# A change to a kernel

A Trainium2 kernel in raw Bass. Each change is traced through the code before it is run; then its result is given, and at the end why.

## The inputs

From the reference program:

~~~python
kernel_name = 'mk_xattn_ffn_d1_seqx_r4_3cdfb0'
~~~

The reference program's inputs, by name, type and shape:

~~~text
x: float32 [128, 128, 256]
ctx_1024: float32 [128, 128, 256]
L0_xattn_Wq: float32 [256, 256]
L0_xattn_bq: float32 [256]
L0_xattn_Wk: float32 [256, 256]
L0_xattn_bk: float32 [256]
L0_xattn_Wv: float32 [256, 256]
L0_xattn_bv: float32 [256]
L0_xattn_Wo: float32 [256, 256]
L0_xattn_bo: float32 [256]
L0_ffn_W1: float32 [256, 128]
L0_ffn_b1: float32 [128]
L0_ffn_W2: float32 [128, 8]
L0_ffn_b2: float32 [8]
L0_ffn_expert_W: float32 [8, 256, 256]
L0_ffn_expert_b: float32 [8, 256]
~~~

## The kernel

This version passes the check below. Parts that the changes do not touch are left out, as marked.

~~~python
import concourse.bass as bass
from concourse import mybir
from contextlib import ExitStack
F32 = mybir.dt.float32
F32R = mybir.dt.float32r
BF16 = mybir.dt.bfloat16
U32 = mybir.dt.uint32
I32 = mybir.dt.int32
ALU = mybir.AluOpType
ACT = mybir.ActivationFunctionType
def build(nc, x, ctx, wq, bq, wk, bk, wv, bv, wo, bo, w1, b1, w2, b2, we, be, out):
    TILES, P, D = x.shape
    KC = D // P
    E = we.shape[0]
    FF = w1.shape[1]
    C = 32
    NCH = P // C
    PAIRS = D // C
    HD = C // 2
    EPS = 1e-5
    TOKENS = TILES * P
    CAP = TOKENS + P
    SPARE = E * CAP
    ROW = D + 4
    MEAN, RSTD, TOKEN = D, D + 2, D + 3
    NOBODY = 1 << 20
    SLOTS = TILES + E
    STAGES = 5
    RING = 8
    WEIGHTS = 16 * (4 + E + 3 + 6)
    POOL_MADE = 18
    MADE = KC + 8
    FILL_STEPS = E + 4 + 3 * (E - 1) + 4
    with ExitStack() as stack:
        def sb(name, shape, dt=F32):
            return stack.enter_context(nc.sbuf_tensor(name, shape, dt))
        def bank(name):
            return stack.enter_context(nc.psum_tensor(name, [P, 512], F32))
        def sem(name):
            return stack.enter_context(nc.semaphore(name))
        buckets = nc.dram_tensor("buckets", (SPARE + P, ROW), F32, kind="Internal").ap()
        ident = sb("ident", [P, P])
        tri = sb("tri", [P, P])
        before = sb("before", [P, P], BF16)
        ones = sb("ones", [P, P], BF16)
# ... lines 46 to 56 left out
        bias_qkv = sb("bias_qkv", [P, 3 * D])
        bias_o = sb("bias_o", [P, D])
        bias_1 = sb("bias_1", [FF, 1])
        bias_2 = sb("bias_2", [P, E])
        stage_w = sb("stage_w", [P, KC, E, D])
        wqkv_hi = sb("wqkv_hi", [P, KC, 3 * D], F32R)
        wqkv_lo = sb("wqkv_lo", [P, KC, 3 * D], F32R)
# ... lines 64 to 73 left out
        w2_sb = sb("w2_sb", [FF, E])
        x_in = sb("x_in", [P, 2, D])
        ctx_in = sb("ctx_in", [P, 2, D])
        st1 = sb("st1", [P, 6])
        mv1 = sb("mv1", [P, 2])
# ... lines 79 to 81 left out
        xc_hi = sb("xc_hi", [P, 2 * D], F32R)
        xc_lo = sb("xc_lo", [P, 2 * D], F32R)
        qk = sb("qk", [P, 2 * D])
        v = sb("v", [P, 2, D])
        qk_exp = sb("qk_exp", [P, 2 * D])
        qk_pos = sb("qk_pos", [P, 2 * D])
        qkp = sb("qkp", [P, 2 * D])
        qkT = sb("qkT", [P, 2, PAIRS, C])
        qsel = sb("qsel", [P, 2, PAIRS, 2, C])
        state = sb("state", [P, PAIRS, C])
        scores = sb("scores", [P, PAIRS, 2, C])
# ... lines 93 to 101 left out
        attT_hi = sb("attT_hi", [P, D], F32R)
        attT_lo = sb("attT_lo", [P, D], F32R)
# ... lines 104 to 109 left out
        hT = sb("hT", [FF, P])
        logits = sb("logits", [P, E])
        top = sb("top", [P, 8])
        pick = sb("pick", [P, 8], U32)
        onehot = sb("onehot", [P, E], BF16)
        onehots = sb("onehots", [P, E], BF16)
        ranked = sb("ranked", [P, E])
        rank = sb("rank", [P, 1])
        place = sb("place", [P, 2], U32)
        count = sb("count", [P, E])
# ... lines 120 to 131 left out
        rows2 = sb("rows2", [P, RING, ROW])
# ... lines 133 to 135 left out
        sums = sb("sums", [P, RING, D])
        token = sb("token", [P, RING], U32)
        b_xc = bank("b_xc")
        b_q = bank("b_q")
        b_kv = bank("b_kv")
        b_sc = bank("b_sc")
        b_st = bank("b_st")
        b_y = bank("b_y")
        b_z = bank("b_z")
        b_o = bank("b_o")
        s_wld = sem("s_wld")
        s_cst = sem("s_cst")
# ... lines 148 to 155 left out
        s_mv1 = sem("s_mv1")
# ... lines 157 to 160 left out
        s_t1 = sem("s_t1")
        s_xch = sem("s_xch")
        s_xcl = sem("s_xcl")
        s_q = sem("s_q")
        s_kv = sem("s_kv")
        s_qb = sem("s_qb")
        s_kvb = sem("s_kvb")
        s_exp = sem("s_exp")
        s_qkp = sem("s_qkp")
        s_qkT = sem("s_qkT")
        s_qsel = sem("s_qsel")
        s_states = sem("s_states")
        s_sc = sem("s_sc")
        s_z = sem("s_z")
        s_state = sem("s_state")
        s_scores = sem("s_scores")
        s_zc = sem("s_zc")
        s_zinv = sem("s_zinv")
        s_zprod = sem("s_zprod")
        s_rz = sem("s_rz")
        s_o = sem("s_o")
# ... lines 182 to 186 left out
        s_ath = sem("s_ath")
        s_atl = sem("s_atl")
# ... lines 189 to 199 left out
        s_hT = sem("s_hT")
        s_lgp = sem("s_lgp")
        s_pick = sem("s_pick")
        s_hot = sem("s_hot")
        s_ranked = sem("s_ranked")
        s_rank = sem("s_rank")
        s_place = sem("s_place")
        s_hots = sem("s_hots")
        s_count = sem("s_count")
# ... lines 209 to 219 left out
        def n(t, per=1, k=0):
            i, d = t
            return 2 * per * i + per * d + k
        def half(t):
            i, d = t
            return i + d // 2
        def slot(t):
            return t[1] % 2
        def schedule(eng, step):
            def one(i, u, live):
                step(*((i, u - k) if live(k) else None for k in range(STAGES)))
            lead = STAGES + STAGES % 2
            for j in range(lead):
                one(j // 2, j % 2, lambda k: j - k >= 0)
            with eng.Fori(lead // 2, TILES // 2, 1) as i:
                for u in range(2):
                    one(i, u, lambda k: True)
            for j in range(TILES, TILES + STAGES - 1):
                one(j // 2, j % 2, lambda k: j - k < TILES)
        def tile_no(t):
            return 2 * t[0] + t[1] if isinstance(t[0], int) else TILES
        def of(dram, t):
            return dram.rearrange("(i u) p n -> i u p n", u=2)[bass.ds(half(t), 1), slot(t), :, :]\
                .rearrange("o p n -> (o p) n")
        def m(t, per=1, k=0):
            i, d = t
            return RING * per * i + per * d + k
        def turn(t):
            i, d = t
            return i + d // RING
        def slot_schedule(eng, step):
            for j in range(RING):
                step(*((0, j - k) if j - k >= 0 else None for k in range(3)))
            with eng.Fori(1, SLOTS // RING, 1) as i:
                for u in range(RING):
                    step(*((i, u - k) for k in range(3)))
            for j in range(SLOTS, SLOTS + 2):
                step(*((j // RING, j % RING - k) if j - k < SLOTS else None for k in range(3)))
        def slot_no_of(t):
            return RING * t[0] + t[1] if isinstance(t[0], int) else SLOTS
# ... lines 260 to 277 left out
            def step(norm, project, attend, merge, route):
                if norm:
                    if tile_no(norm) >= 2:
                        sp.wait_ge(s_xb, n(norm, k=-1))
                        sp.wait_ge(s_xn, n(norm, k=-1))
                    sp.dma_start(x_in[:, slot(norm), :], of(x, norm)).then_inc(s_x[slot(norm)], 16)
                    if tile_no(norm) >= 2:
                        sp.wait_ge(s_t1, n(norm, k=-1))
                    sp.dma_start(ctx_in[:, slot(norm), :], of(ctx, norm)).then_inc(s_ctx[slot(norm)], 16)
# ... lines 287 to 292 left out
            def slot_step(load, transpose, multiply):
                if load:
                    r = load[1] % RING
                    first_row = sp.value_load(row_of[0:1, bass.ds(m(load), 1)], min_val=0, max_val=SPARE)
                    if slot_no_of(load) >= RING:
                        sp.wait_ge(s_outs[r], 16 * turn(load))
                    sp.dma_start(rows2[:, r, :], buckets[bass.ds(first_row, P), :]).then_inc(s_rows2[r], 16)
            slot_schedule(sp, slot_step)
        @block.gpsimd
        def _(pool):
# ... lines 303 to 329 left out
            def step(norm, project, attend, merge, route):
                if norm:
                    pool.wait_ge(s_mv1, n(norm, k=1))
                    pool.tensor_tensor(ve1[:, :], mv1[:, 1:2], eps_col[:, :], ALU.add).then_inc(s_ve1, 1)
                    pool.wait_ge(s_ve1, n(norm, k=1))
                    pool.tensor_tensor(rstd1[:, :], ve1[:, :], neg_half[:, :], ALU.pow).then_inc(s_rstd1, 1)
                if attend:
                    pool.wait_ge(s_zinv, n(attend, k=1))
                    pool.tensor_tensor(z_prod[:, :], z[:, :], z_inv[:, :], ALU.mult).then_inc(s_zprod, 1)
                if project:
                    if tile_no(project) >= 2:
                        pool.wait_ge(s_x1s, n(project, k=-1))
                    pool.wait_ge(s_x[slot(project)], 16 * half(project) + 16)
                    pool.tensor_tensor(xb[:, slot(project), :], x_in[:, slot(project), :], bias_o[:, :],
                                       ALU.add).then_inc(s_xb, 1)
                if merge:
                    pool.wait_ge(s_mv2, n(merge, k=1))
                    pool.tensor_tensor(ve2[:, :], row[:, slot(merge), MEAN + 1:MEAN + 2], eps_col[:, :],
                                       ALU.add).then_inc(s_ve2, 1)
                    pool.wait_ge(s_ve2, n(merge, k=1))
                    pool.tensor_tensor(row[:, slot(merge), RSTD:RSTD + 1], ve2[:, :], neg_half[:, :],
                                       ALU.pow).then_inc(s_rstd2, 1)
                    pool.tensor_copy(row[:, slot(merge), TOKEN:TOKEN + 1].bitcast(U32),
                                     tokens[:, bass.ds(n(merge), 1)]).then_inc(s_token, 1)
                if route:
                    pool.wait_ge(s_place, n(route, k=1))
                    pool.wait_ge(s_token, n(route, k=1))
                    pool.tensor_tensor(onehots[:, :], onehots[:, :], onehot[:, :], ALU.add).then_inc(s_hots, 1)
                    pool.indirect_dma_start(buckets, bass.IndirectOffsetOnAxis(place[:, slot(route):slot(route) + 1], 0),
                                            row[:, slot(route), :], None).then_inc(s_bucket[slot(route)], 16)
                if attend:
                    pool.wait_ge(s_res, n(attend, k=1))
                    pool.wait_ge(s_rz, n(attend, k=1))
                    pool.tensor_tensor(att[:, :], res[:, :], rz[:, :], ALU.mult).then_inc(s_att, 1)
            schedule(pool, step)
            pool.wait_ge(s_count, 3)
            for e in range(E):
                pool.indirect_dma_start(buckets, bass.IndirectOffsetOnAxis(pad_place[:, e:e + 1], 0),
                                        pad_row[:, :], None).then_inc(s_pad, 16)
            def slot_step(load, transpose, multiply):
                if multiply:
                    pool.wait_ge(s_sums, m(multiply, k=1))
                    pool.wait_ge(s_tok2, m(multiply, k=1))
                if load:
                    r = load[1] % RING
                    pool.wait_ge(s_rows2[r], 16 * turn(load) + 16)
                    pool.tensor_tensor(token[:, r:r + 1], rows2[:, r, TOKEN:TOKEN + 1].bitcast(U32), zero_u[:, :],
                                       ALU.add).then_inc(s_tok2, 1)
                if multiply:
                    r = multiply[1] % RING
                    pool.indirect_dma_start(out.rearrange("t p n -> (t p) n"),
                                            bass.IndirectOffsetOnAxis(token[:, r:r + 1], 0), sums[:, r, :], None,
                                            bounds_check=TOKENS - 1, oob_is_err=False).then_inc(s_outs[r], 16)
            slot_schedule(pool, slot_step)
            for r in range(RING):
                pool.wait_ge(s_outs[r], 16 * (SLOTS // RING))
        @block.scalar
        def _(act):
            act.preload_act_table_set("natural_log_exp_and_others")
            act.wait_ge(s_wld, WEIGHTS)
            act.activation(wqkv_hi[:, :, :], stage_small[:, :, 0:3 * D], ACT.Copy).then_inc(s_hi, 1)
            act.activation(wo_hi[:, :, :], stage_small[:, :, 3 * D:4 * D], ACT.Copy).then_inc(s_hi, 1)
            act.activation(be_hi[:, :, :], stage_be[:, :, :], ACT.Copy).then_inc(s_hi, 1)
# ... lines 393 to 395 left out
            act.activation(ones_row[:, :], tri[0:1, :], ACT.Copy).then_inc(s_hi, 1)
            act.wait_ge(s_cst, MADE)
            def step(norm, project, attend, merge, route):
                if attend:
                    act.wait_ge(s_states, n(attend, k=1))
                    act.activation(state[C:2 * C, :, :], b_st[C:2 * C, 0:D].rearrange("p (a b) -> p a b", b=C),
                                   ACT.Copy).then_inc(s_state, 1)
                    act.activation(state[2 * C:P, :, :], b_st[2 * C:P, 0:D].rearrange("p (a b) -> p a b", b=C),
                                   ACT.Copy).then_inc(s_state, 1)
                    act.wait_ge(s_z, n(attend, k=1))
                    act.activation(z[:, :], b_z[:, 0:D], ACT.Copy).then_inc(s_zc, 1)
                    act.activation(z_ln[:, :], b_z[:, 0:D], ACT.Ln).then_inc(s_zc, 1)
                    act.wait_ge(s_zc, n(attend, 2, 2))
                    act.activation(z_inv[:, :], z_ln[:, :], ACT.Exp, scale=-1.0).then_inc(s_zinv, 1)
                if route:
                    act.wait_ge(s_x2T, n(route, k=1))
                    act.activation(x2_f[:, :], b_z[:, 0:D], ACT.Copy).then_inc(s_x2f, 1)
                if project:
                    act.wait_ge(s_qb, n(project, k=1))
                    act.wait_ge(s_kvb, n(project, 2, 1))
                    act.activation(qk_exp[:, :], qk[:, :], ACT.Exp).then_inc(s_exp, 1)
                if route:
                    act.wait_ge(s_hid, n(route, k=1))
                    act.activation(hT[:, :], b_o[0:FF, 0:P], ACT.Relu, bias=bias_1[:, :]).then_inc(s_hT, 1)
                if project:
                    act.activation(qk_pos[:, :], qk[:, :], ACT.Relu).then_inc(s_exp, 1)
                if merge:
                    act.wait_ge(s_attT, n(merge, k=1))
                    act.activation(attT_hi[:, :], b_sc[:, 0:D], ACT.Copy).then_inc(s_ath, 1)
                if norm:
                    act.wait_ge(s_t1, n(norm, k=1))
                    act.activation(xc_hi[:, :], b_xc[:, :], ACT.Copy).then_inc(s_xch, 1)
                if project:
                    act.wait_ge(s_qkT, n(project, k=1))
                    for h in range(2):
                        act.activation(qsel[:, slot(project), :, h, :], qkT[:, 0, :, :], ACT.Copy,
                                       scale=head_sel[:, h:h + 1]).then_inc(s_qsel, 1)
                if attend:
                    act.wait_ge(s_o, n(attend, k=1))
                    act.activation(res0[:, :, :],
                                   b_o[:, :].rearrange("p (a h b) -> p a h b", h=2, b=C)[:, :, 0, :],
                                   ACT.Copy, scale=head_sel[:, 0:1]).then_inc(s_res0, 1)
            schedule(act, step)
            def slot_step(load, transpose, multiply):
                if transpose:
                    act.wait_ge(s_x3T, m(transpose, k=1))
                    act.activation(x3_hi[:, transpose[1] % 2, :], (b_xc, b_sc)[transpose[1] % 2][:, 0:D],
                                   ACT.Copy).then_inc(s_x3h, 1)
            slot_schedule(act, slot_step)
        @block.vector
        def _(dve):
            dve.memset(head_sel[:, 0:1], 0.0).then_inc(s_cst, 1)
            dve.memset(head_sel[:, 1:2], 1.0).then_inc(s_cst, 1)
            dve.memset(one_e[:, :], 1.0).then_inc(s_cst, 1)
            dve.wait_ge(s_cst, 3)
            for c in range(NCH):
                dve.memset(head_sel[C * c:C * c + HD, 0:1], 1.0)
                last = dve.memset(head_sel[C * c:C * c + HD, 1:2], 0.0)
            last.then_inc(s_cst, 1)
            dve.wait_ge(s_const, POOL_MADE)
            for c in range(NCH):
                for h in range(2 * PAIRS):
                    last = dve.tensor_copy(chunk_mask[C * c:C * c + C, h, :], tri[C * c:C * c + C, C * c:C * c + C])
            last.then_inc(s_cst, 1)
            dve.wait_ge(s_hi, KC + 4)
            dve.tensor_tensor(wqkv_lo[:, :, :], stage_small[:, :, 0:3 * D], wqkv_hi[:, :, :].bitcast(F32),
                              ALU.subtract).then_inc(s_cst, 1)
            dve.tensor_tensor(wo_lo[:, :, :], stage_small[:, :, 3 * D:4 * D], wo_hi[:, :, :].bitcast(F32),
                              ALU.subtract).then_inc(s_cst, 1)
            dve.tensor_tensor(be_lo[:, :, :], stage_be[:, :, :], be_hi[:, :, :].bitcast(F32), ALU.subtract).then_inc(s_cst, 1)
            for k in range(KC):
                dve.tensor_tensor(we_lo[:, k, :, :], stage_w[:, k, :, :], we_hi[:, k, :, :].bitcast(F32),
                                  ALU.subtract).then_inc(s_cst, 1)
            dve.wait_ge(s_cst, MADE)
            def step(norm, project, attend, merge, route):
                if norm:
                    dve.wait_ge(s_x[slot(norm)], 16 * half(norm) + 16)
                    dve.bn_stats(st1[:, :], x_in[:, slot(norm), :]).then_inc(s_st1, 1)
                    dve.wait_ge(s_st1, n(norm, k=1))
                if attend:
                    dve.wait_ge(s_sc, n(attend, k=1))
                    dve.tensor_tensor(scores[:, :, :, :].rearrange("p a h b -> p (a h b)"), b_sc[:, :],
                                      chunk_mask[:, :, :].rearrange("p a b -> p (a b)"), ALU.mult).then_inc(s_scores, 1)
                if norm:
                    dve.bn_aggr(mv1[:, :], st1[:, :]).then_inc(s_mv1, 1)
                if project:
                    dve.wait_ge(s_q, n(project, k=1))
                    dve.tensor_tensor(qk[:, 0:D], b_q[:, 0:D], bias_qkv[:, 0:D], ALU.add).then_inc(s_qb, 1)
                if norm:
                    dve.wait_ge(s_rstd1, n(norm, k=1))
                    if tile_no(norm) >= 1:
                        dve.wait_ge(s_t1, n(norm))
                    dve.tensor_scalar(xn[:, :], x_in[:, slot(norm), :], mv1[:, 0:1], rstd1[:, 0:1],
                                      ALU.subtract, ALU.mult).then_inc(s_xn, 1)
                if project:
                    dve.wait_ge(s_kv, n(project, k=1))
                    dve.tensor_tensor(qk[:, D:2 * D], b_kv[:, 0:D], bias_qkv[:, D:2 * D], ALU.add).then_inc(s_kvb, 1)
                    dve.tensor_tensor(v[:, slot(project), :], b_kv[:, D:2 * D], bias_qkv[:, 2 * D:3 * D],
                                      ALU.add).then_inc(s_kvb, 1)
                if attend:
                    dve.wait_ge(s_zprod, n(attend, k=1))
                    dve.scalar_tensor_tensor(rz[:, :], z_prod[:, :], 2.0, z_inv[:, :], ALU.subtract, ALU.mult,
                                             reverse0=True).then_inc(s_rz, 1)
                if route:
                    dve.wait_ge(s_lgp, n(route, k=1))
                    dve.tensor_tensor(logits[:, :], b_z[:, 0:E], bias_2[:, :], ALU.add).then_inc(s_pick, 1)
                    dve.wait_ge(s_pick, n(route, 3, 1))
                if project:
                    dve.wait_ge(s_exp, n(project, 2, 2))
                    dve.scalar_tensor_tensor(qkp[:, :], qk_exp[:, :], 1.0, qk_pos[:, :], ALU.min, ALU.add).then_inc(s_qkp, 1)
                if route:
                    dve.max(top[:, :], logits[:, :]).then_inc(s_pick, 1)
                    dve.wait_ge(s_pick, n(route, 3, 2))
                if merge:
                    dve.wait_ge(s_ath, n(merge, k=1))
                    dve.tensor_tensor(attT_lo[:, :], b_sc[:, 0:D], attT_hi[:, :].bitcast(F32), ALU.subtract).then_inc(s_atl, 1)
                if route:
                    dve.max_index(pick[:, :], top[:, :], logits[:, :]).then_inc(s_pick, 1)
                if project:
                    dve.wait_ge(s_qkp, n(project, k=1))
                    dve.transpose(qkT[:, :, :, :].rearrange("p q a b -> p (q a b)"), qkp[:, :]).then_inc(s_qkT, 1)
                if route:
                    if tile_no(route) >= 1:
                        dve.wait_ge(s_hots, n(route))
                    dve.wait_ge(s_pick, n(route, 3, 3))
                    dve.tensor_scalar(onehot[:, :], iota8[:, :], pick[:, 0:1], None, ALU.is_equal).then_inc(s_hot, 1)
                if norm:
                    dve.wait_ge(s_xch, n(norm, k=1))
                    dve.tensor_tensor(xc_lo[:, :], b_xc[:, :], xc_hi[:, :].bitcast(F32), ALU.subtract).then_inc(s_xcl, 1)
                if merge:
                    dve.wait_ge(s_y, n(merge, k=1))
                    dve.wait_ge(s_xb, n(merge, k=1))
                    if tile_no(merge) >= 2:
                        dve.wait_ge(s_bucket[slot(merge)], 16 * half(merge))
                    dve.tensor_tensor(row[:, slot(merge), 0:D], b_y[:, 0:D], xb[:, slot(merge), :], ALU.add).then_inc(s_x1s, 1)
                    dve.wait_ge(s_x1s, n(merge, k=1))
                    dve.bn_stats(st2[:, :], row[:, slot(merge), 0:D]).then_inc(s_st2, 1)
                    dve.wait_ge(s_st2, n(merge, k=1))
                if attend:
                    dve.wait_ge(s_res0, n(attend, k=1))
                    dve.scalar_tensor_tensor(resT[:, :, :],
                                             b_o[:, :].rearrange("p (a h b) -> p a h b", h=2, b=C)[:, :, 1, :],
                                             head_sel[:, 1:2], res0[:, :, :], ALU.mult, ALU.add).then_inc(s_resT, 1)
                if merge:
                    dve.bn_aggr(row[:, slot(merge), MEAN:MEAN + 2], st2[:, :]).then_inc(s_mv2, 1)
                if attend:
                    dve.wait_ge(s_resT, n(attend, k=1))
                    dve.transpose(res[:, :], resT[:, :, :].rearrange("p a b -> p (a b)")).then_inc(s_res, 1)
                if route:
                    dve.wait_ge(s_ranked, n(route, k=1))
                    dve.scalar_tensor_tensor(ranked[:, :], b_q[:, D:D + E], 1.0, onehot[:, :], ALU.mult, ALU.mult,
                                             accum_out=rank[:, :]).then_inc(s_rank, 1)
                    dve.wait_ge(s_rank, n(route, k=1))
                    dve.tensor_scalar(place[:, slot(route):slot(route) + 1], pick[:, 0:1], float(CAP), rank[:, 0:1],
                                      ALU.mult, ALU.add).then_inc(s_place, 1)
                if merge:
                    dve.wait_ge(s_rstd2, n(merge, k=1))
                    dve.tensor_scalar(x2n[:, :], row[:, slot(merge), 0:D], row[:, slot(merge), MEAN:MEAN + 1],
                                      row[:, slot(merge), RSTD:RSTD + 1], ALU.subtract, ALU.mult).then_inc(s_x2n, 1)
            schedule(dve, step)
            done = [0]
            def chain(ins):
                done[0] += 1
                ins.then_inc(s_fill, 1)
                dve.wait_ge(s_fill, done[0])
            dve.wait_ge(s_count, 1)
            dve.tensor_copy(count[:, :], b_q[:, 0:E]).then_inc(s_count, 1)
            dve.wait_ge(s_count, 2)
            dve.tensor_tensor(pad_place[:, :], count[:, :], pad_at[:, :], ALU.add).then_inc(s_count, 1)
            for e in range(E):
                chain(dve.tensor_scalar(over[:, :], multiples[:, :], count[0:1, e:e + 1], None, ALU.is_lt, ALU.add,
# ... lines 567 to 583 left out
            def slot_step(load, transpose, multiply):
                if transpose:
                    dve.wait_ge(s_x3h, m(transpose, k=1))
                    dve.tensor_tensor(x3_lo[:, transpose[1] % 2, :], (b_xc, b_sc)[transpose[1] % 2][:, 0:D],
                                      x3_hi[:, transpose[1] % 2, :].bitcast(F32), ALU.subtract).then_inc(s_x3l, 1)
                if load:
                    r = load[1] % RING
                    dve.wait_ge(s_rows2[r], 16 * turn(load) + 16)
                    if slot_no_of(load) >= 2:
                        dve.wait_ge(s_x3T, m(load, k=-1))
                    dve.tensor_scalar(x3n[:, load[1] % 2, :], rows2[:, r, 0:D], rows2[:, r, MEAN:MEAN + 1],
                                      rows2[:, r, RSTD:RSTD + 1], ALU.subtract, ALU.mult).then_inc(s_x3n, 1)
                if multiply:
                    r = multiply[1] % RING
                    dve.wait_ge(s_prod, m(multiply, k=1))
                    if slot_no_of(multiply) >= RING:
                        dve.wait_ge(s_outs[r], 16 * turn(multiply))
                    dve.tensor_tensor(sums[:, r, :], (b_q, b_kv)[multiply[1] % 2][:, 0:D], rows2[:, r, 0:D],
                                      ALU.add).then_inc(s_sums, 1)
            slot_schedule(dve, slot_step)
        @block.tensor
        def _(pe):
            pe.wait_ge(s_const, POOL_MADE)
            pe.wait_ge(s_cst, MADE)
            pe.wait_ge(s_wld, WEIGHTS)
            def split_product(dst, lhs_hi, lhs_lo, rhs_hi, rhs_lo, last_of_group=True):
                parts = [(k, a, b) for k in range(KC) for a, b in
                         ((lhs_hi, rhs_hi), (lhs_hi, rhs_lo), (lhs_lo, rhs_hi))]
                for i, (k, a, b) in enumerate(parts):
                    last = pe.matmul(dst, a(k), b(k), start=(i == 0), stop=(last_of_group and i == len(parts) - 1))
                return last
            def rows(c):
                return slice(C * c, C * c + C)
            def step(norm, project, attend, merge, route):
                a = slot(attend) if attend else 0
                if attend:
                    pe.wait_ge(s_qkp, n(attend, k=1))
                    pe.wait_ge(s_kvb, n(attend, 2, 2))
                    for p in range(PAIRS):
                        for c in range(NCH - 1, 0, -1):
                            last = pe.matmul(b_st[rows(c), C * p:C * p + C], qkp[0:C * c, D + C * p:D + C * p + C],
                                             v[0:C * c, a, C * p:C * p + C], start=True, stop=True)
                    last.then_inc(s_states, 1)
                    if tile_no(attend) >= 3:
                        pe.wait_ge(s_pick, n(attend, 3, -8))
                    pe.matmul(b_z[:, 0:D], tri[:, :], qkp[:, 0:D], start=True, stop=True).then_inc(s_z, 1)
                    pe.wait_ge(s_cst, MADE)
                    pe.wait_ge(s_qkT, n(attend, k=1))
                    pe.wait_ge(s_qsel, n(attend, 2, 2))
                    for p in range(PAIRS):
                        for c in range(NCH):
                            last = pe.matmul(b_sc[rows(c), 2 * C * p:2 * C * (p + 1)], qkT[rows(c), 1, p, :],
                                             qsel[rows(c), a, p, :, :], start=True, stop=True)
                    last.then_inc(s_sc, 1)
                if project:
                    pe.wait_ge(s_xcl, n(project, k=1))
                    if tile_no(project) >= 4:
                        pe.wait_ge(s_rank, n(project, k=-3))
                    split_product(b_q[:, 0:D],
                                  lambda k: xc_hi[:, k * P:(k + 1) * P], lambda k: xc_lo[:, k * P:(k + 1) * P],
                                  lambda k: wqkv_hi[:, k, 0:D], lambda k: wqkv_lo[:, k, 0:D]).then_inc(s_q, 1)
                if route:
                    pe.wait_ge(s_x2n, n(route, k=1))
                    if attend:
                        pe.wait_ge(s_zc, n(attend, 2, 2))
                    for k in range(KC):
                        last = pe.transpose(b_z[:, k * P:(k + 1) * P], x2n[:, k * P:(k + 1) * P], ident[:, :])
                    last.then_inc(s_x2T, 1)
                if project:
                    if tile_no(project) >= 1:
                        pe.wait_ge(s_kvb, n(project, 2))
                    split_product(b_kv[:, :],
                                  lambda k: xc_hi[:, D + k * P:D + (k + 1) * P], lambda k: xc_lo[:, D + k * P:D + (k + 1) * P],
                                  lambda k: wqkv_hi[:, k, D:3 * D], lambda k: wqkv_lo[:, k, D:3 * D]).then_inc(s_kv, 1)
                if route:
                    pe.wait_ge(s_x2f, n(route, k=1))
                    pe.wait_ge(s_resT, n(route, k=2 if merge else 1))
                    for k in range(KC):
                        last = pe.matmul(b_o[0:FF, 0:P], w1_sb[:, k, :], x2_f[:, k * P:(k + 1) * P],
                                         start=(k == 0), stop=(k == KC - 1))
                    last.then_inc(s_hid, 1)
                if merge:
                    pe.wait_ge(s_att, n(merge, k=1))
                    if attend:
                        pe.wait_ge(s_scores, n(attend, k=1))
                    for k in range(KC):
                        last = pe.transpose(b_sc[:, k * P:(k + 1) * P], att[:, k * P:(k + 1) * P], ident[:, :])
                    last.then_inc(s_attT, 1)
                if norm:
                    pe.wait_ge(s_xn, n(norm, k=1))
                    pe.wait_ge(s_ctx[slot(norm)], 16 * half(norm) + 16)
                    if project:
                        pe.wait_ge(s_xcl, n(norm))
                    for k in range(KC):
                        pe.transpose(b_xc[:, k * P:(k + 1) * P], xn[:, k * P:(k + 1) * P], ident[:, :])
                    for k in range(KC):
                        last = pe.transpose(b_xc[:, D + k * P:D + (k + 1) * P],
                                            ctx_in[:, slot(norm), k * P:(k + 1) * P], ident[:, :])
                    last.then_inc(s_t1, 1)
                if route:
                    pe.wait_ge(s_hT, n(route, k=1))
                    pe.matmul(b_z[:, 0:E], hT[:, :], w2_sb[:, :], start=True, stop=True).then_inc(s_lgp, 1)
                if attend:
                    pe.wait_ge(s_cst, MADE)
                    pe.wait_ge(s_state, n(attend, 2, 2))
                    pe.wait_ge(s_scores, n(attend, k=1))
                    if merge:
                        pe.wait_ge(s_resT, n(attend))
                    for p in range(PAIRS):
                        for c in range(NCH):
                            last = pe.matmul(b_o[rows(c), 2 * C * p:2 * C * (p + 1)], v[rows(c), a, C * p:C * p + C],
                                             scores[rows(c), p, :, :], start=True, stop=(c == 0))
                        for c in range(1, NCH):
                            last = pe.matmul(b_o[rows(c), 2 * C * p:2 * C * (p + 1)], state[rows(c), p, :],
                                             qsel[rows(c), a, p, :, :], start=False, stop=True)
                    last.then_inc(s_o, 1)
                if merge:
                    pe.wait_ge(s_atl, n(merge, k=1))
                    if tile_no(merge) >= 1:
                        pe.wait_ge(s_x1s, n(merge))
                    split_product(b_y[:, 0:D],
                                  lambda k: attT_hi[:, k * P:(k + 1) * P], lambda k: attT_lo[:, k * P:(k + 1) * P],
                                  lambda k: wo_hi[:, k, :], lambda k: wo_lo[:, k, :]).then_inc(s_y, 1)
                if route:
                    pe.wait_ge(s_hot, n(route, k=1))
                    if project:
                        pe.wait_ge(s_qb, n(project, k=1))
                    if tile_no(route) >= 1:
                        pe.wait_ge(s_hots, n(route))
                    pe.matmul(b_q[:, D:D + E], before[:, :], onehot[:, :], start=True, stop=False)
                    pe.matmul(b_q[:, D:D + E], ones[:, :], onehots[:, :], start=False, stop=True).then_inc(s_ranked, 1)
            schedule(pe, step)
            pe.wait_ge(s_hots, TILES)
            pe.wait_ge(s_rank, TILES)
            pe.matmul(b_q[:, 0:E], ones[:, :], onehots[:, :], start=True, stop=True).then_inc(s_count, 1)
            pe.wait_ge(s_fill, FILL_STEPS)
            def slot_step(load, transpose, multiply):
                if transpose:
                    h = transpose[1] % 2
                    pe.wait_ge(s_x3n, m(transpose, k=1))
                    if slot_no_of(transpose) >= 2:
                        pe.wait_ge(s_x3l, m(transpose, k=-1))
                    for k in range(KC):
                        last = pe.transpose((b_xc, b_sc)[h][:, k * P:(k + 1) * P], x3n[:, h, k * P:(k + 1) * P], ident[:, :])
                    last.then_inc(s_x3T, 1)
                if multiply:
                    h = multiply[1] % 2
                    e = pe.value_load(expert_of[0:1, bass.ds(m(multiply), 1)], min_val=0, max_val=E - 1)
                    pe.wait_ge(s_x3l, m(multiply, k=1))
                    if slot_no_of(multiply) >= 2:
                        pe.wait_ge(s_sums, m(multiply, k=-1))
                    dst = (b_q, b_kv)[h][:, 0:D]
                    split_product(dst,
                                  lambda k: x3_hi[:, h, k * P:(k + 1) * P], lambda k: x3_lo[:, h, k * P:(k + 1) * P],
                                  lambda k: we_hi[:, k, bass.ds(e, 1), :], lambda k: we_lo[:, k, bass.ds(e, 1), :],
                                  last_of_group=False)
                    pe.matmul(dst, ones_row[:, :], be_hi[0:1, bass.ds(e, 1), :], start=False, stop=False)
                    pe.matmul(dst, ones_row[:, :], be_lo[0:1, bass.ds(e, 1), :], start=False, stop=True)\
                        .then_inc(s_prod, 1)
            slot_schedule(pe, slot_step)
_INS = ["x", "ctx_1024", "L0_xattn_Wq", "L0_xattn_bq", "L0_xattn_Wk", "L0_xattn_bk", "L0_xattn_Wv",
        "L0_xattn_bv", "L0_xattn_Wo", "L0_xattn_bo", "L0_ffn_W1", "L0_ffn_b1", "L0_ffn_W2", "L0_ffn_b2",
        "L0_ffn_expert_W", "L0_ffn_expert_b"]
def kernel(**inputs):
# ... lines 748 to 752 left out
    for name in _INS:
        a = np.ascontiguousarray(inputs[name])
        arrays[f"in_{name}"] = a
        args.append(nc.dram_tensor(f"in_{name}", a.shape, mybir.dt.from_np(a.dtype), kind="ExternalInput").ap())
    out = nc.dram_tensor("out", arrays["in_x"].shape, F32, kind="ExternalOutput").ap()
# ... lines 758 to 760 left out
~~~

## The check

Each version is built for the chip and then run in the instruction-level simulator with its race detector on. The run must end, and the outputs must be finite and agree with the reference within bounds. A version can fail by a data race, a semaphore race, a deadlock, NaN or inf, wrong values, a read of memory that it has not written, or a refusal by the build. The simulator fills memory that was never written with NaN and refuses most reads of bytes that still belong to an earlier tile. The race detector takes semaphore waits and drains, with what follows from them, as order. Queue order serves between TensorE's matmuls and transposes, except in the row-tile case below; on another engine it does not order a compute instruction's write after an earlier compute instruction's read, whatever the distance. It also counts as data races, when nothing orders them, two engines on one PSUM bank and 32-partition quadrant, reads included; two matmuls from different row tiles of one tiling mode into one bank and quadrant; and two Pool instructions in which different Q7 cores both read or both write the same 16 partitions, the cores being counted from each operand's start partition. A wait on an engine's compute instruction covers its earlier compute instructions. Most reads of SBUF or PSUM bytes last written under another tensor's name are refused, padding included.

## Change 1, to the kernel above

~~~diff
--- before.py
+++ after.py
@@ -136,8 +136,8 @@
         sums = sb("sums", [P, RING, D])
         token = sb("token", [P, RING], U32)
         b_xc = bank("b_xc")
-        b_q = bank("b_q")
-        b_kv = bank("b_kv")
+        b_qk = bank("b_qk")
+        b_v = bank("b_v")
         b_sc = bank("b_sc")
         b_st = bank("b_st")
         b_y = bank("b_y")
@@ -161,10 +161,10 @@
         s_t1 = sem("s_t1")
         s_xch = sem("s_xch")
         s_xcl = sem("s_xcl")
-        s_q = sem("s_q")
-        s_kv = sem("s_kv")
-        s_qb = sem("s_qb")
-        s_kvb = sem("s_kvb")
+        s_qk = sem("s_qk")
+        s_v = sem("s_v")
+        s_qkb = sem("s_qkb")
+        s_vb = sem("s_vb")
         s_exp = sem("s_exp")
         s_qkp = sem("s_qkp")
         s_qkT = sem("s_qkT")
@@ -402,6 +402,8 @@
                                    ACT.Copy).then_inc(s_state, 1)
                     act.activation(state[2 * C:P, :, :], b_st[2 * C:P, 0:D].rearrange("p (a b) -> p a b", b=C),
                                    ACT.Copy).then_inc(s_state, 1)
+                    if tile_no(attend) >= 1:
+                        act.wait_ge(s_rz, n(attend))
                     act.wait_ge(s_z, n(attend, k=1))
                     act.activation(z[:, :], b_z[:, 0:D], ACT.Copy).then_inc(s_zc, 1)
                     act.activation(z_ln[:, :], b_z[:, 0:D], ACT.Ln).then_inc(s_zc, 1)
@@ -411,8 +413,7 @@
                     act.wait_ge(s_x2T, n(route, k=1))
                     act.activation(x2_f[:, :], b_z[:, 0:D], ACT.Copy).then_inc(s_x2f, 1)
                 if project:
-                    act.wait_ge(s_qb, n(project, k=1))
-                    act.wait_ge(s_kvb, n(project, 2, 1))
+                    act.wait_ge(s_qkb, n(project, k=1))
                     act.activation(qk_exp[:, :], qk[:, :], ACT.Exp).then_inc(s_exp, 1)
                 if route:
                     act.wait_ge(s_hid, n(route, k=1))
@@ -472,15 +473,19 @@
                     dve.wait_ge(s_x[slot(norm)], 16 * half(norm) + 16)
                     dve.bn_stats(st1[:, :], x_in[:, slot(norm), :]).then_inc(s_st1, 1)
                     dve.wait_ge(s_st1, n(norm, k=1))
+                if project:
+                    dve.wait_ge(s_qk, n(project, k=1))
+                    dve.tensor_tensor(qk[:, :], b_qk[:, :], bias_qkv[:, 0:2 * D], ALU.add).then_inc(s_qkb, 1)
+                if norm:
+                    dve.bn_aggr(mv1[:, :], st1[:, :]).then_inc(s_mv1, 1)
                 if attend:
                     dve.wait_ge(s_sc, n(attend, k=1))
                     dve.tensor_tensor(scores[:, :, :, :].rearrange("p a h b -> p (a h b)"), b_sc[:, :],
                                       chunk_mask[:, :, :].rearrange("p a b -> p (a b)"), ALU.mult).then_inc(s_scores, 1)
-                if norm:
-                    dve.bn_aggr(mv1[:, :], st1[:, :]).then_inc(s_mv1, 1)
-                if project:
-                    dve.wait_ge(s_q, n(project, k=1))
-                    dve.tensor_tensor(qk[:, 0:D], b_q[:, 0:D], bias_qkv[:, 0:D], ALU.add).then_inc(s_qb, 1)
+                if project:
+                    dve.wait_ge(s_v, n(project, k=1))
+                    dve.tensor_tensor(v[:, slot(project), :], b_v[:, 0:D], bias_qkv[:, 2 * D:3 * D],
+                                      ALU.add).then_inc(s_vb, 1)
                 if norm:
                     dve.wait_ge(s_rstd1, n(norm, k=1))
                     if tile_no(norm) >= 1:
@@ -488,40 +493,35 @@
                     dve.tensor_scalar(xn[:, :], x_in[:, slot(norm), :], mv1[:, 0:1], rstd1[:, 0:1],
                                       ALU.subtract, ALU.mult).then_inc(s_xn, 1)
                 if project:
-                    dve.wait_ge(s_kv, n(project, k=1))
-                    dve.tensor_tensor(qk[:, D:2 * D], b_kv[:, 0:D], bias_qkv[:, D:2 * D], ALU.add).then_inc(s_kvb, 1)
-                    dve.tensor_tensor(v[:, slot(project), :], b_kv[:, D:2 * D], bias_qkv[:, 2 * D:3 * D],
-                                      ALU.add).then_inc(s_kvb, 1)
+                    dve.wait_ge(s_exp, n(project, 2, 2))
+                    dve.scalar_tensor_tensor(qkp[:, :], qk_exp[:, :], 1.0, qk_pos[:, :], ALU.min, ALU.add).then_inc(s_qkp, 1)
+                if route:
+                    dve.wait_ge(s_lgp, n(route, k=1))
+                    dve.tensor_tensor(logits[:, :], b_z[:, 0:E], bias_2[:, :], ALU.add).then_inc(s_pick, 1)
+                    dve.wait_ge(s_pick, n(route, 3, 1))
+                if merge:
+                    dve.wait_ge(s_ath, n(merge, k=1))
+                    dve.tensor_tensor(attT_lo[:, :], b_sc[:, 0:D], attT_hi[:, :].bitcast(F32), ALU.subtract).then_inc(s_atl, 1)
+                if route:
+                    dve.max(top[:, :], logits[:, :]).then_inc(s_pick, 1)
+                    dve.wait_ge(s_pick, n(route, 3, 2))
+                if project:
+                    dve.wait_ge(s_qkp, n(project, k=1))
+                    dve.transpose(qkT[:, :, :, :].rearrange("p q a b -> p (q a b)"), qkp[:, :]).then_inc(s_qkT, 1)
+                if route:
+                    dve.max_index(pick[:, :], top[:, :], logits[:, :]).then_inc(s_pick, 1)
                 if attend:
                     dve.wait_ge(s_zprod, n(attend, k=1))
                     dve.scalar_tensor_tensor(rz[:, :], z_prod[:, :], 2.0, z_inv[:, :], ALU.subtract, ALU.mult,
                                              reverse0=True).then_inc(s_rz, 1)
-                if route:
-                    dve.wait_ge(s_lgp, n(route, k=1))
-                    dve.tensor_tensor(logits[:, :], b_z[:, 0:E], bias_2[:, :], ALU.add).then_inc(s_pick, 1)
-                    dve.wait_ge(s_pick, n(route, 3, 1))
-                if project:
-                    dve.wait_ge(s_exp, n(project, 2, 2))
-                    dve.scalar_tensor_tensor(qkp[:, :], qk_exp[:, :], 1.0, qk_pos[:, :], ALU.min, ALU.add).then_inc(s_qkp, 1)
-                if route:
-                    dve.max(top[:, :], logits[:, :]).then_inc(s_pick, 1)
-                    dve.wait_ge(s_pick, n(route, 3, 2))
-                if merge:
-                    dve.wait_ge(s_ath, n(merge, k=1))
-                    dve.tensor_tensor(attT_lo[:, :], b_sc[:, 0:D], attT_hi[:, :].bitcast(F32), ALU.subtract).then_inc(s_atl, 1)
-                if route:
-                    dve.max_index(pick[:, :], top[:, :], logits[:, :]).then_inc(s_pick, 1)
-                if project:
-                    dve.wait_ge(s_qkp, n(project, k=1))
-                    dve.transpose(qkT[:, :, :, :].rearrange("p q a b -> p (q a b)"), qkp[:, :]).then_inc(s_qkT, 1)
+                if norm:
+                    dve.wait_ge(s_xch, n(norm, k=1))
+                    dve.tensor_tensor(xc_lo[:, :], b_xc[:, :], xc_hi[:, :].bitcast(F32), ALU.subtract).then_inc(s_xcl, 1)
                 if route:
                     if tile_no(route) >= 1:
                         dve.wait_ge(s_hots, n(route))
                     dve.wait_ge(s_pick, n(route, 3, 3))
                     dve.tensor_scalar(onehot[:, :], iota8[:, :], pick[:, 0:1], None, ALU.is_equal).then_inc(s_hot, 1)
-                if norm:
-                    dve.wait_ge(s_xch, n(norm, k=1))
-                    dve.tensor_tensor(xc_lo[:, :], b_xc[:, :], xc_hi[:, :].bitcast(F32), ALU.subtract).then_inc(s_xcl, 1)
                 if merge:
                     dve.wait_ge(s_y, n(merge, k=1))
                     dve.wait_ge(s_xb, n(merge, k=1))
@@ -543,7 +543,7 @@
                     dve.transpose(res[:, :], resT[:, :, :].rearrange("p a b -> p (a b)")).then_inc(s_res, 1)
                 if route:
                     dve.wait_ge(s_ranked, n(route, k=1))
-                    dve.scalar_tensor_tensor(ranked[:, :], b_q[:, D:D + E], 1.0, onehot[:, :], ALU.mult, ALU.mult,
+                    dve.scalar_tensor_tensor(ranked[:, :], b_v[:, D:D + E], 1.0, onehot[:, :], ALU.mult, ALU.mult,
                                              accum_out=rank[:, :]).then_inc(s_rank, 1)
                     dve.wait_ge(s_rank, n(route, k=1))
                     dve.tensor_scalar(place[:, slot(route):slot(route) + 1], pick[:, 0:1], float(CAP), rank[:, 0:1],
@@ -559,7 +559,7 @@
                 ins.then_inc(s_fill, 1)
                 dve.wait_ge(s_fill, done[0])
             dve.wait_ge(s_count, 1)
-            dve.tensor_copy(count[:, :], b_q[:, 0:E]).then_inc(s_count, 1)
+            dve.tensor_copy(count[:, :], b_v[:, 0:E]).then_inc(s_count, 1)
             dve.wait_ge(s_count, 2)
             dve.tensor_tensor(pad_place[:, :], count[:, :], pad_at[:, :], ALU.add).then_inc(s_count, 1)
             for e in range(E):
@@ -598,7 +598,7 @@
                     dve.wait_ge(s_prod, m(multiply, k=1))
                     if slot_no_of(multiply) >= RING:
                         dve.wait_ge(s_outs[r], 16 * turn(multiply))
-                    dve.tensor_tensor(sums[:, r, :], (b_q, b_kv)[multiply[1] % 2][:, 0:D], rows2[:, r, 0:D],
+                    dve.tensor_tensor(sums[:, r, :], (b_qk, b_v)[multiply[1] % 2][:, 0:D], rows2[:, r, 0:D],
                                       ALU.add).then_inc(s_sums, 1)
             slot_schedule(dve, slot_step)
         @block.tensor
@@ -616,9 +616,29 @@
                 return slice(C * c, C * c + C)
             def step(norm, project, attend, merge, route):
                 a = slot(attend) if attend else 0
+                def score(pairs):
+                    for p in pairs:
+                        for c in range(NCH):
+                            last = pe.matmul(b_sc[rows(c), 2 * C * p:2 * C * (p + 1)], qkT[rows(c), 1, p, :],
+                                             qsel[rows(c), a, p, :, :], start=True, stop=True)
+                    return last
+                def attention(pairs):
+                    for p in pairs:
+                        for c in range(NCH):
+                            last = pe.matmul(b_o[rows(c), 2 * C * p:2 * C * (p + 1)], v[rows(c), a, C * p:C * p + C],
+                                             scores[rows(c), p, :, :], start=True, stop=(c == 0))
+                        for c in range(1, NCH):
+                            last = pe.matmul(b_o[rows(c), 2 * C * p:2 * C * (p + 1)], state[rows(c), p, :],
+                                             qsel[rows(c), a, p, :, :], start=False, stop=True)
+                    return last
+                def project_to(dst, of_ctx, first):
+                    at = D * of_ctx
+                    return split_product(dst, lambda k: xc_hi[:, at + k * P:at + (k + 1) * P],
+                                         lambda k: xc_lo[:, at + k * P:at + (k + 1) * P],
+                                         lambda k: wqkv_hi[:, k, first:first + D], lambda k: wqkv_lo[:, k, first:first + D])
                 if attend:
                     pe.wait_ge(s_qkp, n(attend, k=1))
-                    pe.wait_ge(s_kvb, n(attend, 2, 2))
+                    pe.wait_ge(s_vb, n(attend, k=1))
                     for p in range(PAIRS):
                         for c in range(NCH - 1, 0, -1):
                             last = pe.matmul(b_st[rows(c), C * p:C * p + C], qkp[0:C * c, D + C * p:D + C * p + C],
@@ -627,21 +647,14 @@
                     if tile_no(attend) >= 3:
                         pe.wait_ge(s_pick, n(attend, 3, -8))
                     pe.matmul(b_z[:, 0:D], tri[:, :], qkp[:, 0:D], start=True, stop=True).then_inc(s_z, 1)
-                    pe.wait_ge(s_cst, MADE)
+                if project:
+                    pe.wait_ge(s_xcl, n(project, k=1))
+                    if tile_no(project) >= 1:
+                        pe.wait_ge(s_qkb, n(project))
+                    project_to(b_qk[:, 0:D], 0, 0)
+                if attend:
                     pe.wait_ge(s_qkT, n(attend, k=1))
                     pe.wait_ge(s_qsel, n(attend, 2, 2))
-                    for p in range(PAIRS):
-                        for c in range(NCH):
-                            last = pe.matmul(b_sc[rows(c), 2 * C * p:2 * C * (p + 1)], qkT[rows(c), 1, p, :],
-                                             qsel[rows(c), a, p, :, :], start=True, stop=True)
-                    last.then_inc(s_sc, 1)
-                if project:
-                    pe.wait_ge(s_xcl, n(project, k=1))
-                    if tile_no(project) >= 4:
-                        pe.wait_ge(s_rank, n(project, k=-3))
-                    split_product(b_q[:, 0:D],
-                                  lambda k: xc_hi[:, k * P:(k + 1) * P], lambda k: xc_lo[:, k * P:(k + 1) * P],
-                                  lambda k: wqkv_hi[:, k, 0:D], lambda k: wqkv_lo[:, k, 0:D]).then_inc(s_q, 1)
                 if route:
                     pe.wait_ge(s_x2n, n(route, k=1))
                     if attend:
@@ -649,12 +662,16 @@
                     for k in range(KC):
                         last = pe.transpose(b_z[:, k * P:(k + 1) * P], x2n[:, k * P:(k + 1) * P], ident[:, :])
                     last.then_inc(s_x2T, 1)
-                if project:
-                    if tile_no(project) >= 1:
-                        pe.wait_ge(s_kvb, n(project, 2))
-                    split_product(b_kv[:, :],
-                                  lambda k: xc_hi[:, D + k * P:D + (k + 1) * P], lambda k: xc_lo[:, D + k * P:D + (k + 1) * P],
-                                  lambda k: wqkv_hi[:, k, D:3 * D], lambda k: wqkv_lo[:, k, D:3 * D]).then_inc(s_kv, 1)
+                if attend:
+                    score(range(PAIRS // 2))
+                if project:
+                    project_to(b_qk[:, D:2 * D], 1, D).then_inc(s_qk, 1)
+                if attend:
+                    score(range(PAIRS // 2, PAIRS)).then_inc(s_sc, 1)
+                if project:
+                    if tile_no(project) >= 4:
+                        pe.wait_ge(s_rank, n(project, k=-3))
+                    project_to(b_v[:, 0:D], 1, 2 * D).then_inc(s_v, 1)
                 if route:
                     pe.wait_ge(s_x2f, n(route, k=1))
                     pe.wait_ge(s_resT, n(route, k=2 if merge else 1))
@@ -672,31 +689,22 @@
                 if norm:
                     pe.wait_ge(s_xn, n(norm, k=1))
                     pe.wait_ge(s_ctx[slot(norm)], 16 * half(norm) + 16)
-                    if project:
-                        pe.wait_ge(s_xcl, n(norm))
                     for k in range(KC):
                         pe.transpose(b_xc[:, k * P:(k + 1) * P], xn[:, k * P:(k + 1) * P], ident[:, :])
                     for k in range(KC):
                         last = pe.transpose(b_xc[:, D + k * P:D + (k + 1) * P],
                                             ctx_in[:, slot(norm), k * P:(k + 1) * P], ident[:, :])
                     last.then_inc(s_t1, 1)
-                if route:
-                    pe.wait_ge(s_hT, n(route, k=1))
-                    pe.matmul(b_z[:, 0:E], hT[:, :], w2_sb[:, :], start=True, stop=True).then_inc(s_lgp, 1)
-                if attend:
-                    pe.wait_ge(s_cst, MADE)
+                if attend:
                     pe.wait_ge(s_state, n(attend, 2, 2))
                     pe.wait_ge(s_scores, n(attend, k=1))
                     if merge:
                         pe.wait_ge(s_resT, n(attend))
-                    for p in range(PAIRS):
-                        for c in range(NCH):
-                            last = pe.matmul(b_o[rows(c), 2 * C * p:2 * C * (p + 1)], v[rows(c), a, C * p:C * p + C],
-                                             scores[rows(c), p, :, :], start=True, stop=(c == 0))
-                        for c in range(1, NCH):
-                            last = pe.matmul(b_o[rows(c), 2 * C * p:2 * C * (p + 1)], state[rows(c), p, :],
-                                             qsel[rows(c), a, p, :, :], start=False, stop=True)
-                    last.then_inc(s_o, 1)
+                if route:
+                    pe.wait_ge(s_hT, n(route, k=1))
+                    pe.matmul(b_z[:, 0:E], hT[:, :], w2_sb[:, :], start=True, stop=True).then_inc(s_lgp, 1)
+                if attend:
+                    attention(range(PAIRS // 2))
                 if merge:
                     pe.wait_ge(s_atl, n(merge, k=1))
                     if tile_no(merge) >= 1:
@@ -704,18 +712,20 @@
                     split_product(b_y[:, 0:D],
                                   lambda k: attT_hi[:, k * P:(k + 1) * P], lambda k: attT_lo[:, k * P:(k + 1) * P],
                                   lambda k: wo_hi[:, k, :], lambda k: wo_lo[:, k, :]).then_inc(s_y, 1)
+                if attend:
+                    attention(range(PAIRS // 2, PAIRS)).then_inc(s_o, 1)
                 if route:
                     pe.wait_ge(s_hot, n(route, k=1))
                     if project:
-                        pe.wait_ge(s_qb, n(project, k=1))
+                        pe.wait_ge(s_vb, n(project, k=1))
                     if tile_no(route) >= 1:
                         pe.wait_ge(s_hots, n(route))
-                    pe.matmul(b_q[:, D:D + E], before[:, :], onehot[:, :], start=True, stop=False)
-                    pe.matmul(b_q[:, D:D + E], ones[:, :], onehots[:, :], start=False, stop=True).then_inc(s_ranked, 1)
+                    pe.matmul(b_v[:, D:D + E], before[:, :], onehot[:, :], start=True, stop=False)
+                    pe.matmul(b_v[:, D:D + E], ones[:, :], onehots[:, :], start=False, stop=True).then_inc(s_ranked, 1)
             schedule(pe, step)
             pe.wait_ge(s_hots, TILES)
             pe.wait_ge(s_rank, TILES)
-            pe.matmul(b_q[:, 0:E], ones[:, :], onehots[:, :], start=True, stop=True).then_inc(s_count, 1)
+            pe.matmul(b_v[:, 0:E], ones[:, :], onehots[:, :], start=True, stop=True).then_inc(s_count, 1)
             pe.wait_ge(s_fill, FILL_STEPS)
             def slot_step(load, transpose, multiply):
                 if transpose:
@@ -732,7 +742,7 @@
                     pe.wait_ge(s_x3l, m(multiply, k=1))
                     if slot_no_of(multiply) >= 2:
                         pe.wait_ge(s_sums, m(multiply, k=-1))
-                    dst = (b_q, b_kv)[h][:, 0:D]
+                    dst = (b_qk, b_v)[h][:, 0:D]
                     split_product(dst,
                                   lambda k: x3_hi[:, h, k * P:(k + 1) * P], lambda k: x3_lo[:, h, k * P:(k + 1) * P],
                                   lambda k: we_hi[:, k, bass.ds(e, 1), :], lambda k: we_lo[:, k, bass.ds(e, 1), :],
~~~

### Trace

1. Hunks in order.
- Banks `b_q`/`b_kv` become `b_qk`/`b_v`. Semaphores `s_q, s_kv, s_qb, s_kvb` become `s_qk, s_v, s_qkb, s_vb`.
- ACT: a new `s_rz` wait goes before z. The exp waits on `s_qkb` only.
- DVE: q and k take one fused add into `qk`; `v` is separate; scores follow `bn_aggr`; `rz` moves behind `max_index`; `xc_lo` moves ahead of `onehot`; rank, count and `sums` read the new banks.
- PE: helpers `score`, `attention` and `project_to`. q goes to `b_qk[:, 0:D]`, k to `b_qk[:, D:2D]`, v to `b_v[:, 0:D]`, the ranking to `b_v[:, D:D+E]`. The halves of scores and attention are interleaved with other work. The norm's `s_xcl` wait and two `s_cst` waits go. `s_lgp` moves behind the attention waits.

2. Shapes. `b_xc[:, :]` has 512 columns and fills `xc_hi` of 2*D, so D = 256 and PAIRS = 8. `qk[:, :]`, `b_qk[:, :]` and `bias_qkv[:, 0:2 * D]` are all [P,512]. The add has one PSUM input and one SBUF input, which VectorE allows. `b_v[:, D:D+E]` fits. The names are replaced in every printed use; some lines are left out (567 to 583 among them), and nothing is assumed of them. The bank count stays at eight.

3. Accumulation in `b_qk`: does the k group's `start=True` damage q? The q group is complete when k starts. The Trainium skill's PSUM page says that `first_mm` clears bits, not data, over the bank, and nothing adds to q afterwards. In `b_v`, v and the ranking are likewise sequential groups on disjoint columns. Attention for pair p opens quadrant c, then adds for the same p before p+1 opens, and the `b_y` product between the halves is in another bank. No partial sum is lost.

4. `b_qk` reuse. At project tile 1, PE waits `s_qkb` ≥ n(project) = 1, which is tile 0's fused read. At tile 5 it waits for 5. Only DVE reads this bank. `s_qk` is incremented on the k group's last matmul; matmuls complete in order, so q is there too. Closed by `pe.wait_ge(s_qkb, n(project))`.

5. `b_v` reuse. Before v of tile p, DVE must have read v of p-1 and the rank of p-4. The step's opening `s_vb` wait is n(attend,k=1) = (p-1)+1 = p. `s_rank` ≥ p-3 covers rank tiles 0 to p-4; the guard `>= 4` fits, since route tile 0 shares the step of project 3. There the ranking goes out after v, with `s_vb` ≥ project+1. In the last steps, without project, `s_hots` ≥ route follows Pool's `s_place` wait, which follows the earlier rank. The final count waits `s_rank` ≥ TILES.

6. The removed `s_xcl` wait before the norm transposes: does `b_xc` lose its guard? The old value was n(norm). Project is norm-1, and the project block waits n(project,k=1) = n(norm) earlier in the same step. That wait also covers ACT's read, through `s_xch`. `xc_hi` is rewritten after `s_t1`, and all three projections precede those transposes on PE. `xc_lo` follows `s_xch`. The removed wait was redundant. The two `s_cst` waits repeat PE's opening one.

7. `qk`, `qk_exp` and `qk_pos`. Tile p's fused write comes after DVE waited `s_exp` ≥ 2p in the previous step, so ACT has read the old `qk`. ACT's Exp overwrites `qk_exp` after `s_qkb` of p+1 tiles, and that instruction follows the earlier `qkp` read on DVE; a wait covers earlier ones. One `s_qkb` now covers both halves of `qk`.

8. `qkp`, `qkT`, `v` and `qsel`. DVE writes `qkp` after `s_qk` of this step, which PE posts after the state and z matmuls that read the old one. `qkT` is written after `s_sc`, at the end of the second score half; PE had waited `s_qsel`, so ACT's reads of `qkT` are over. `v` slot p%2 was last used by attend p-2, in the previous step; `s_v` comes after that attention on PE. `qsel` has the same two slots, and ACT reaches it through `s_qkT`, which follows `s_qk`. Closed for all four.

9. The moved `rz`: can ACT overwrite `z_inv` before DVE reads it? At attend a, ACT now waits `s_rz` ≥ a, so the old `rz` is done, and with it Pool's read of `z`. Pool writes the new `z_prod` only after `s_zinv`. The new `rz` is written after `s_zprod`, which lies behind Pool's previous `att` in Pool's stream, so the old `rz` value has been used. This was the place where the reordering needed a guard, and the added wait supplies it.

10. `b_z`. At attend ≥ 3, z waits `s_pick` ≥ 3(a-3)+1, the logits read of the previous route. For a = 1, 2, does PE know that ACT read z of a-1? `s_qkp` of a follows DVE's `s_exp` wait, and ACT's Exp comes after both z copies in the step. So the loss of the early `rz` does no harm. Route transposes wait `s_zc`; the logits matmul comes after the `s_x2f` wait.

11. `b_sc` and `b_o`. The next step's first score half overwrites `b_sc` after PE waited `s_atl` in the merge block (behind ACT's `s_ath`) and `s_scores`. `attention` follows `s_resT` and, with route present, `s_hT`; the move of the logits block keeps that wait ahead of attention. Row tile c writes only quadrant c in both helpers, so different row tiles do not meet. `state` and `b_st` are guarded by `s_states` and `s_state` as printed.

12. Write after read on DVE. `max_index` rewrites `pick` while the last `place` read it: `s_lgp` depends on `s_x2n`, a DVE instruction behind that `place`. `top` and `logits` are covered by the `s_pick` 3,3 wait. `st1` and `mv1` are covered by `s_rstd1`. RAW pairs keep their waits: `s_qkp` before the transpose, `s_pick` 2 before `max_index`, `s_pick` 3 before `onehot`.

13. Deadlock, a middle step. PE: states, z, q (previous `s_xcl`), `s_zc` from ACT (needs last step's `s_rz`), transposes, scores, `s_qk`, `s_sc`, `s_v`. DVE: qk, mv1, scores, v, `xn` through Pool. ACT: `x2_f`, Exp; PE hid needs `s_resT` of the previous attend; hT, Relu. DVE `qkp`. PE merge transposes, norm, lgp. DVE logits, `attT_lo`, max, `qkT`, `rz`, `xc_lo`, `onehot`. PE y, `s_o`. ACT qsel, `res0`. DVE resT, res; PE ranked needs `s_hot`, posted earlier. No wait points backward in the step. In the first steps the absent stages drop both sides of each pair.

14. Expert phase. `b_qk` and `b_v` are first written after `s_fill`, behind DVE's count copy and all earlier bank reads; alternation by slot parity keeps its `s_sums` wait.

15. Weighing. No fault is found. The riskiest change is the later `rz`, with ACT's rewrite of `z_inv`; `act.wait_ge(s_rz, n(attend))` closes it. Next is `b_v` shared with the ranking, closed by `s_rank` and `s_vb`. The forecast is that the version passes.

Verdict before the run: it passes the check (chance of passing: 90 in 100).

### Result

The version passed the check.

## Why change 1 passed

A near version failed with a data race:

~~~text
RaceCondition: Single-core race (core 0)
WRITE(z) without proper synchronization with prior op READ(z) which is Pool instruction #31, but this WRITE is only synchronized with Pool instructions through #30.
Prior Instruction I-461 :  PL TensorTensor wait:S[s_zinv]>=1 out=[dt.float32@z_prod_set:[[256, 128], [1, 256]]] in=[dt.float32@z_set:[[256, 128], [1, 256]], dt.float32@z_inv_set:[[256, 128], [1, 256]]] op=AluOpType.mult  update:S[s_zprod]++1
Current Instruction I-881 : ACT Activation wait:S[s_z]>=2 out=[dt.float32@z_set:[[256, 128], [1, 256]]] in=[dt.float32@b_z_set:[[512, 128], [1, 256]], 0, 1, 0] func=ActivationFunctionType.Copy  update:S[s_zc]++1
~~~

From that version to this one (the hunks that bear on the fault; 3 others are left out):

~~~diff
--- before.py
+++ after.py
@@ -403,4 +403,6 @@
                     act.activation(state[2 * C:P, :, :], b_st[2 * C:P, 0:D].rearrange("p (a b) -> p a b", b=C),
                                    ACT.Copy).then_inc(s_state, 1)
+                    if tile_no(attend) >= 1:
+                        act.wait_ge(s_rz, n(attend))
                     act.wait_ge(s_z, n(attend, k=1))
                     act.activation(z[:, :], b_z[:, 0:D], ACT.Copy).then_inc(s_zc, 1)
~~~

The risky spot is the moved `rz`. In the kernel before the change, DVE issued `rz`, with its `s_zprod` wait, before the `s_exp` wait and the `qkp` write. PE's next z matmul waits `s_qkp`, so by `s_z` the Pool product was known to be finished. After the change `rz` stands behind the `qkp` write and the `qkT` transpose, so `s_qkp` no longer carries Pool's read of `z` and `z_inv`.

The near version lacks the wait. Its message names ACT's Copy into `z` (I-881, waiting `s_z` >= 2) against Pool's `z_prod` product (I-461, waiting `s_zinv` >= 1), with ACT synchronized with Pool only through #30 while the read is #31. These are attend tiles 1 and 0.

In the passing version `act.wait_ge(s_rz, n(attend))` stands before the Copy. At attend 1 it asks for 1. `rz` of tile 0 is issued after DVE waited `s_zprod` >= 1, so the Pool read is over, and DVE's own read of `z_inv` is over too. The rule, that a wait covers what follows from it, is stated with the check. The 3 other hunks of the near diff are not shown, and the message names only the `z` pair.

On a chip. No chip run of this version is shown, and a pass in the simulator leaves that open.

The trace in hindsight. Step 9 decided it: it asked whether `z_inv` could be overwritten, and noted that the same wait covers "Pool's read of `z`", the pair in the near message. Step 9 named `z_inv` first, while the checker met `z` first; both are closed by one line. Step 6 is true but brief in "`xc_lo` follows `s_xch`": the old reads are covered because `s_xch` follows `s_t1`, behind the projections on PE. Step 12 is false in part where it says that `mv1` is covered by `s_rstd1`: that wait covers Pool's read, but DVE's own `xn` reads `mv1` after it. That read is covered by DVE's `s_xch` wait before `xc_lo`, which follows `s_t1` and so PE's `s_xn` wait; the conclusion holds. Step 13's deadlock walk is settled by the pass. Step 2 left the unprinted lines 567 to 583 open; the pass settles them for the simulator.

When a consumer is moved later on its engine, list the semaphores posted between its old and new place: whoever relied on them for the buffers it read, or for reads that its own waits cover (here Pool's read of `z`), needs some wait from which the end of those reads follows, such as one on the consumer's own semaphore, before overwriting those buffers.
